# A change to a kernel

A Trainium2 kernel in raw Bass for eight cores. Each change is traced through the code before it is run; then its result is given, and at the end why.

## The inputs

The reference program's inputs, by name, type and shape, before any split over the cores:

~~~text
x: float32 [16, 128, 1024]
ctx_4096: float32 [16, 128, 1024]
L0_xattn_Wq: float32 [1024, 1024]
L0_xattn_bq: float32 [1024]
L0_xattn_Wk: float32 [1024, 256]
L0_xattn_bk: float32 [256]
L0_xattn_Wv: float32 [1024, 256]
L0_xattn_bv: float32 [256]
L0_xattn_Wo: float32 [1024, 1024]
L0_xattn_bo: float32 [1024]
L0_ffn_kernel: bool [1024, 1024]
L0_ffn_scale: float32 []
~~~

## The kernel

This version passes the check below.

~~~python
import concourse.bass as bass
from concourse import mybir
F32 = mybir.dt.float32
F32R = mybir.dt.float32r
F16 = mybir.dt.float16
ALU = mybir.AluOpType
ACT = mybir.ActivationFunctionType
AX = mybir.AxisListType.X
N_CORES = 8
N_BATCH = 16
NB = N_BATCH // N_CORES
P = 128
D = 1024
KC = D // P
TOK = NB * P
HD = 32
NKV = 8
G = 4
U4 = P // HD
J = NKV // U4
KV = NKV * HD
HI, LO = 0, 1
TERMS = ((HI, HI), (HI, LO), (LO, HI))
EPS = 1e-5
SOFTMAX_SCALE = float(HD) ** -0.5
P_EXC = 0.8
N_EXC = round(D * P_EXC)
INHIBIT = -4.0
FFN_UP = 256.0
HALF = D // 2
KVX = TOK + 2 * KV
RAW = 6
PR = 4
N_COLS = J * G + J + KV + 1
KB = 1024
WQ_PAIRS = KC // 2
KVX_CUT = TOK + KV
C_BK, C_BV, C_SCALE = J * G, J * G + J, J * G + J + KV
WQ0_AFTER = (6, 7, 7, 7)
def raw_order():
    order = []
    for k in range(KC):
        order += [("kvx", k, 0, KVX_CUT), ("kvx", k, KVX_CUT, KVX)] if k == 0 else [("kvx", k, 0, KVX)]
        order += [("wq", 0, pair) for pair in range(WQ_PAIRS) if WQ0_AFTER[pair] == k]
    order += [("wq", 1, pair) for pair in range(WQ_PAIRS)] + [("wo", k) for k in range(KC)]
    return order
RAW_CHUNKS = raw_order()
C_WQ1 = RAW_CHUNKS.index(("wq", 1, 0))
C_WO = RAW_CHUNKS.index(("wo", 0))
GROUPS = tuple((b, j) for j in range(J) for b in range(NB))
UNITS = tuple((b, j, u) for b, j in GROUPS for u in range(U4))
N_UNIT = len(UNITS)
FFN_COLS = (((0, HALF), (HALF, D)), ((0, HALF), (HALF, D - P), (D - P, D)))
FFN_FIRST = (0, len(FFN_COLS[0]))
N_WARM = 17
SP_STEPS = (
    ("load_x", 0), ("load_raw", 0), ("load_raw", 1), ("load_raw", 2), ("load_raw", 3), ("load_x", 1),
    ("load_raw", 4), ("load_raw", 5), ("load_raw", 6), ("load_raw", 7), ("load_raw", 9), ("load_raw", 8),
    ("load_cols",), ("load_raw", 10), ("load_raw", 11), ("load_raw", 12), ("load_raw", 13), ("load_raw", 14),
    ("load_raw", 15), ("load_raw", 16), ("load_raw", 17), ("load_raw", 18), ("load_raw", 19), ("load_raw", 20),
    ("turn_v",), ("load_raw", 21), ("load_bo",), ("load_raw", 22), ("load_raw", 23), ("load_raw", 24),
    ("store", 0, 0), ("store", 0, 1), ("store", 1, 0), ("store", 1, 1), ("store", 1, 2),)
POOL_STEPS = (
    ("inv_std", 0), ("split_lo", 3, 0, 1), ("inv_std", 1), ("scale_consts",), ("split_lo", 8, 0, 2),
    ("split_lo", 12, 1, 2), ("split_lo", 13, 0, 2), ("split_lo", 14, 1, 2), ("split_lo", 16, 1, 2),
    ("split_lo", 16, 0, 2), ("split_lo", 17, 1, 2), ("normalise", 0), ("normalise", 1), ("normalise", 2),
    ("normalise", 3), ("split_lo", 17, 0, 2), ("split_lo", 19, 0, 2), ("normalise", 4), ("normalise", 5),
    ("normalise", 6), ("normalise", 7), ("split_lo", 18, 0, 2), ("split_lo", 19, 1, 2), ("normalise", 8),
    ("normalise", 9), ("normalise", 10), ("normalise", 11), ("load_ffn",), ("normalise", 12), ("normalise", 13),
    ("normalise", 14), ("normalise", 15), ("add_bo", 0), ("add_bo", 1), ("inv_std", 2), ("inv_std", 3),)
ACT_STEPS = (
    ("split_hi", 0), ("split_hi", 1), ("split_hi", 2), ("split_hi", 3), ("xt_out", 0), ("split_hi", 4),
    ("split_hi", 5), ("split_hi", 6), ("split_hi", 7), ("split_hi", 9), ("split_hi", 8), ("xt_out", 1),
    ("k_out", 0), ("split_hi", 10), ("split_hi", 11), ("k_out", 1), ("split_hi", 12), ("split_hi", 13),
    ("split_hi", 14), ("q_out", 0, 0), ("split_hi", 15), ("q_out", 0, 1), ("q_out", 0, 2), ("split_hi", 16),
    ("q_out", 0, 3), ("split_hi", 17), ("exps", 0), ("exps", 1), ("exps", 2), ("q_out", 1, 0), ("exps", 3),
    ("q_out", 1, 1), ("split_hi", 19), ("split_hi", 18), ("exps", 4), ("exps", 5), ("exps", 6), ("exps", 7),
    ("y_out", 0), ("q_out", 1, 2), ("q_out", 1, 3), ("split_hi", 20), ("exps", 8), ("exps", 9), ("exps", 10),
    ("exps", 11), ("y_out", 1), ("split_hi", 21), ("split_hi", 23), ("exps", 12), ("exps", 13), ("y_out", 2),
    ("split_hi", 22), ("exps", 14), ("split_hi", 24), ("exps", 15), ("y_out", 3), ("x2t_out", 0),
    ("x2t_out", 1),)
DVE_STEPS = (
    ("x_stats", 0), ("x_norm", 0), ("split_lo", 0, 0, 1), ("split_lo", 1, 0, 1), ("split_lo", 2, 0, 1),
    ("x_stats", 1), ("split_lo", 4, 0, 1), ("split_lo", 5, 0, 1), ("x_norm", 1), ("split_lo", 6, 0, 1),
    ("xt_out", 0), ("split_lo", 7, 0, 1), ("split_lo", 9, 0, 1), ("xt_out", 1), ("split_lo", 8, 1, 2),
    ("split_lo", 10, 0, 1), ("split_lo", 11, 1, 2), ("split_lo", 11, 0, 2), ("v_out", 0),
    ("split_lo", 12, 0, 2), ("split_lo", 14, 0, 2), ("split_lo", 15, 0, 2), ("split_lo", 13, 1, 2),
    ("v_out", 1), ("split_lo", 15, 1, 2), ("row_max", 0), ("row_max", 1), ("row_max", 2), ("recip", 0),
    ("row_max", 3), ("recip", 1), ("recip", 2), ("turn_p", 0), ("recip", 3), ("turn_p", 1), ("turn_p", 2),
    ("row_max", 4), ("row_max", 5), ("turn_p", 3), ("recip", 4), ("row_max", 6), ("row_max", 7), ("recip", 5),
    ("split_lo", 18, 1, 2), ("recip", 6), ("turn_p", 4), ("turn_p", 5), ("recip", 7), ("turn_p", 6),
    ("y_out", 0), ("turn_p", 7), ("row_max", 8), ("row_max", 9), ("split_lo", 20, 0, 2), ("recip", 8),
    ("row_max", 10), ("row_max", 11), ("recip", 9), ("split_lo", 20, 1, 2), ("recip", 10), ("turn_p", 8),
    ("turn_p", 9), ("recip", 11), ("y_out", 1), ("turn_p", 10), ("turn_p", 11), ("row_max", 12),
    ("split_lo", 21, 1, 2), ("row_max", 13), ("split_lo", 23, 0, 2), ("recip", 12), ("row_max", 14),
    ("recip", 13), ("split_lo", 21, 0, 2), ("y_out", 2), ("row_max", 15), ("split_lo", 22, 1, 2),
    ("split_lo", 22, 0, 2), ("split_lo", 24, 0, 2), ("recip", 14), ("turn_p", 12), ("recip", 15),
    ("split_lo", 23, 1, 2), ("turn_p", 13), ("turn_p", 14), ("turn_p", 15), ("split_lo", 24, 1, 2),
    ("x2_out", 0, 0), ("y_out", 3), ("x2_out", 0, 1), ("x2_stats", 0), ("x2_norm", 0), ("x2t_out", 0),
    ("x2_out", 1, 0), ("x2_out", 1, 1), ("x2_stats", 1), ("ffn_out", 0, 0), ("x2_norm", 1), ("x2t_out", 1),
    ("ffn_out", 0, 1), ("ffn_out", 1, 0), ("ffn_out", 1, 1), ("ffn_out", 1, 2),)
PE_STEPS = (
    ("transpose_x", 0), ("kv_chunk", 0), ("kv_chunk", 1), ("kv_chunk", 2), ("kv_chunk", 3), ("kv_chunk", 4),
    ("kv_chunk", 5), ("transpose_x", 1), ("kv_chunk", 6), ("kv_chunk", 7), ("q_steps", 0, 2, 0, 1),
    ("q_steps", 0, 1, 0, 1), ("q_steps", 0, 3, 0, 2), ("q_steps", 0, 2, 1, 2), ("q_steps", 0, 1, 1, 3),
    ("q_steps", 0, 3, 2, 3), ("q_steps", 0, 2, 2, 3), ("q_steps", 0, 0, 0, 2), ("q_steps", 0, 3, 3, 4),
    ("q_steps", 0, 0, 2, 5), ("q_steps", 0, 2, 3, 4), ("q_steps", 0, 1, 3, 5), ("q_steps", 0, 2, 4, 5),
    ("q_steps", 0, 0, 5, 7), ("q_steps", 0, 1, 5, 6), ("q_steps", 0, 0, 7, 8), ("q_steps", 0, 1, 6, 7),
    ("q_steps", 0, 2, 5, 6), ("q_steps", 0, 1, 7, 8), ("q_steps", 0, 2, 6, 8), ("q_steps", 0, 3, 4, 8),
    ("scores", 0), ("q_steps", 1, 0, 0, 2), ("q_steps", 1, 1, 0, 2), ("q_steps", 1, 0, 2, 4),
    ("q_steps", 1, 1, 2, 3), ("q_steps", 1, 0, 4, 7), ("q_steps", 1, 1, 3, 5), ("q_steps", 1, 0, 7, 8),
    ("q_steps", 1, 1, 5, 8), ("q_steps", 1, 2, 0, 2), ("scores", 1), ("q_steps", 1, 2, 2, 5),
    ("q_steps", 1, 3, 0, 1), ("q_steps", 1, 2, 5, 6), ("q_steps", 1, 3, 1, 3), ("attend", 0),
    ("q_steps", 1, 2, 6, 7), ("q_steps", 1, 3, 3, 4), ("q_steps", 1, 2, 7, 8), ("q_steps", 1, 3, 4, 8),
    ("scores", 2), ("project", 0, 0, 0, 1), ("attend", 1), ("project", 0, 1, 0, 1), ("project", 0, 0, 1, 2),
    ("project", 0, 1, 1, 2), ("project", 0, 0, 2, 3), ("project", 0, 1, 2, 3), ("scores", 3),
    ("project", 0, 1, 3, 4), ("project", 0, 0, 3, 4), ("attend", 2), ("project", 1, 0, 0, 3),
    ("project", 1, 1, 0, 1), ("project", 0, 1, 4, 5), ("project", 1, 1, 1, 2), ("project", 1, 0, 3, 4),
    ("project", 0, 0, 4, 7), ("project", 0, 1, 5, 6), ("project", 0, 0, 7, 8), ("project", 0, 1, 6, 7),
    ("project", 1, 1, 2, 3), ("attend", 3), ("project", 1, 1, 3, 4), ("project", 0, 1, 7, 8),
    ("project", 1, 1, 4, 5), ("project", 1, 0, 4, 5), ("project", 1, 1, 5, 7), ("project", 1, 0, 5, 7),
    ("transpose_x2", 0), ("project", 1, 0, 7, 8), ("project", 1, 1, 7, 8), ("ffn", 0, 0, 13),
    ("transpose_x2", 1), ("ffn", 0, 13, 16), ("ffn", 1, 0, 24),)
def nth(table, *step):
    at = table.index(step)
    return sum(other[0] == step[0] for other in table[:at + 1])
def wait(engine, semaphore, count):
    if count > 0:
        engine.wait_ge(semaphore, count)
def attention_ffn(nc, kvx, x, wq, cols, wo, bo, ffn_w, out):
    base = (nc.sbuf_base + 31) // 32 * 32
    R_KVX = base
    R_WQ0 = R_KVX + KC * 2 * KVX * 4
    R_WQ1 = R_WQ0 + 32 * KB
    R_XT = R_WQ1 + 32 * KB
    R_QY = R_XT + 16 * KB
    R_X = R_QY + 16 * KB
    R_PT = R_X + 8 * KB
    R_X2 = R_PT + 8 * KB
    R_RAW = R_X2 + 8 * KB
    R_END = R_RAW + RAW * 4 * KB
    def at(name, shape, dtype, offset):
        return nc.alloc_sbuf_tensor_at(name, shape, dtype, offset=offset)
    cursor = [R_END]
    def const(name, shape, dtype):
        size = 4
        for s in shape[1:]:
            size *= s
        t = at(name, shape, dtype, cursor[0])
        cursor[0] += (size + 31) // 32 * 32
        return t
    kvx_s = at("kvx_s", [P, KC, 2, KVX], F32R, R_KVX)
    wq_s = [at(f"wq_s{j}", [P, WQ_PAIRS, 2, 2, G * P], F32R, r) for j, r in enumerate((R_WQ0, R_WQ1))]
    xt = at("xt", [P, KC, 2, TOK], F32R, R_XT)
    qy = at("qy", [P, J, G, 2, TOK], F32R, R_QY)
    q_s = at("q_s", [P, J, G, 2, TOK], F32, R_QY)
    x_norm_s = [at(f"x_norm{b}", [P, D], F32, R_X + b * 4 * KB) for b in range(NB)]
    pr = [at(f"pr{i}", [P, G, P], F32, R_X + i * 2 * KB) for i in range(PR)]
    pt = [at(f"pt{i}", [P, U4, G, P], F32, r) for i, r in enumerate((R_PT, R_KVX + 40 * KB))]
    raw = [at(f"raw{i}", [P, D], F32, R_RAW + i * 4 * KB) for i in range(RAW)]
    kvx_raw = [at(f"kvx_raw{k}", [P, KVX], F32, R_WQ1 + k * KVX * 4) for k in range(KC)]
    WO_A = 5
    wo_a = at("wo_a", [P, WO_A, 2, D], F32R, R_KVX)
    wo_b = at("wo_b", [P, KC - WO_A, 2, D], F32R, R_WQ0)
    ffn_s = at("ffn_s", [P, KC, D], F16, R_WQ1 + 16 * KB)
    x2 = [at(f"x2_{b}", [P, D], F32, R_X2 + b * 4 * KB) for b in range(NB)]
    xn2 = [at(f"xn2_{b}", [P, D], F32, R_WQ1 + (8 + b * 4) * KB) for b in range(NB)]
    bo_s = at("bo_s", [P, D], F32, R_WQ0 + 24 * KB)
    xnt = [at(f"xnt{b}", [P, 2, KC, P], F16, R_XT + b * 4 * KB) for b in range(NB)]
    v_s = const("v_s", [P, NB, KV], F32)
    v_turned = const("v_turned", [P, U4 - 1, NB, KV], F32)
    k_s = const("k_s", [P, J, TOK], F32)
    ident = const("ident", [P, P], F32)
    cols_s = const("cols_s", [P, N_COLS], F32)
    scale_d = const("scale_d", [P, 1], F32)
    minus_half = const("minus_half", [P, 1], F32)
    st = const("st", [P, 2, 6], F32)
    mv = [const(f"mv{i}", [P, 2], F32) for i in range(2)]
    ve = [const(f"ve{i}", [P, 1], F32) for i in range(2)]
    rstd = [const(f"rstd{i}", [P, 1], F32) for i in range(2)]
    bq_d = const("bq_d", [P, J * G], F32)
    rstd_inh = [const(f"rstd_inh{i}", [P, 1], F32) for i in range(2)]
    nb = [const(f"nb{i}", [P, G], F32) for i in range(U4)]
    sums = [const(f"sums{i}", [P, G], F32) for i in range(2)]
    rsum = [const(f"rsum{i}", [P, G], F32) for i in range(2)]
    assert cursor[0] <= nc.sbuf_usable_end, (cursor[0], nc.sbuf_usable_end)
    y_banks = nc.alloc_psum_tensor("bank6", [P, 2, HALF], F32)
    bank = [nc.alloc_psum_tensor(f"bank{i}", [P, HALF], F32)[:, :] for i in range(6)] + [
        y_banks[:, i, :] for i in range(2)]
    k_bank, v_bank, x_t = bank[0:2], bank[2:4], bank[6:8]
    q_bank = [bank[4:8], [bank[4], bank[5], bank[4], bank[5]]]
    score = bank[0:U4]
    o_bank = [[bank[4], bank[5]], [bank[0], bank[1]]]
    x2t_bank = [[bank[2], bank[3]], [bank[6], bank[7]]]
    ffn_bank = [[bank[4], bank[5]], [bank[2], bank[3], bank[0]]]
    def sem(name):
        return nc.alloc_semaphore(name)
    kvx_loaded = [sem(f"kvx_loaded{i}") for i in range(KC + 1)]
    raw_loaded = [sem(f"raw_loaded{i}") for i in range(RAW)]
    x_loaded = [sem(f"x_loaded{b}") for b in range(NB)]
    out_stored = [sem(f"out_stored{b}") for b in range(NB)]
    const_loaded, bo_loaded, ffn_loaded = sem("const_loaded"), sem("bo_loaded"), sem("ffn_loaded")
    const_made = sem("const_made")
    raw_hi, raw_lo_dve, raw_lo_pool = sem("raw_hi"), sem("raw_lo_dve"), sem("raw_lo_pool")
    kv_done, k_ready, v_ready = sem("kv_done"), sem("k_ready"), sem("v_ready")
    ln_stat, ln_var, ln_ve, ln_rstd, ln_inh = (
        sem("ln_stat"), sem("ln_var"), sem("ln_ve"), sem("ln_rstd"), sem("ln_inh"))
    xn_ready, xt_done, xt_hi, xt_ready = sem("xn_ready"), sem("xt_done"), sem("xt_hi"), sem("xt_ready")
    q_done, q_ready = sem("q_done"), sem("q_ready")
    qk_done, neg_max_ready = sem("qk_done"), sem("neg_max_ready")
    exp_done, rsum_ready, prob_ready = sem("exp_done"), sem("rsum_ready"), sem("prob_ready")
    v_moved, pt_ready, pv_half, pv_done = sem("v_moved"), sem("pt_ready"), sem("pv_half"), sem("pv_done")
    y_hi, y_ready = sem("y_hi"), sem("y_ready")
    xbo_ready, o_done, x2_ready = sem("xbo_ready"), sem("o_done"), sem("x2_ready")
    xn2_ready, x2t_done, x2t_hi, x2t_ready = (
        sem("xn2_ready"), sem("x2t_done"), sem("x2t_hi"), sem("x2t_ready"))
    ffn_done, out_ready = sem("ffn_done"), sem("out_ready")
    N_CONST_MADE = 5
    def raw_part(i, part):
        chunk = RAW_CHUNKS[i]
        if chunk[0] == "kvx":
            _, k, c0, c1 = chunk
            return kvx_s[:, k, part, c0:c1], kvx_raw[k][:, c0:c1]
        slot = raw[slot_use(i) % RAW]
        if chunk[0] == "wq":
            _, j, pair = chunk
            return wq_s[j][:, pair, part, :, :].rearrange("p k c -> p (k c)"), slot[:, :]
        return wo_part(chunk[1], part), slot[:, :]
    def slot_use(i):
        return sum(c[0] != "kvx" for c in RAW_CHUNKS[:i])
    def kvx_count(i):
        return sum(c[0] == "kvx" for c in RAW_CHUNKS[:i])
    def slot_chunk(u):
        return [i for i, c in enumerate(RAW_CHUNKS) if c[0] != "kvx"][u]
    def wo_part(k, part):
        return wo_a[:, k, part, :] if k < WO_A else wo_b[:, k - WO_A, part, :]
    def lo_count(table, i, part):
        pieces = [step for step in table if step[0] == "split_lo"]
        return max((n + 1 for n, (_, chunk, h, halves) in enumerate(pieces)
                    if chunk == i and (part is None or halves == 1 or h == part)), default=0)
    def wait_split(engine, *chunks, part=None):
        wait(engine, raw_lo_pool, max(lo_count(POOL_STEPS, i, part) for i in chunks))
        wait(engine, raw_lo_dve, max(lo_count(DVE_STEPS, i, part) for i in chunks))
    def q_count(j, g):
        return j * G + g + 1
    block = nc.Block()
    with block:
        @block.sync
        def _(sp):
            def load_x(b):
                sp.dma_start(x2[b][:, :], x[b * P:(b + 1) * P, :]).then_inc(x_loaded[b], 16)
            def load_cols():
                sp.dma_start(cols_s[:, :], cols).then_inc(const_loaded, 16)
            def load_raw(i):
                if RAW_CHUNKS[i][0] == "kvx":
                    _, k, c0, c1 = RAW_CHUNKS[i]
                    sp.dma_start(kvx_raw[k][:, c0:c1], kvx[k, :, c0:c1]).then_inc(kvx_loaded[kvx_count(i)], 16)
                else:
                    u = slot_use(i)
                    if u >= RAW:
                        wait_split(sp, slot_chunk(u - RAW))
                    src = wq[RAW_CHUNKS[i][1], RAW_CHUNKS[i][2]] if i < C_WO else wo[RAW_CHUNKS[i][1]]
                    sp.dma_start(raw[u % RAW][:, :], src).then_inc(raw_loaded[u % RAW], 16)
            def turn_v():
                sp.wait_ge(v_ready, NB)
                for t in range(1, U4):
                    cut = P - t * HD
                    sp.dma_start(v_turned[0:cut, t - 1, :, :], v_s[P - cut:P, :, :]).then_inc(v_moved, 16)
                    sp.dma_start(v_turned[cut:P, t - 1, :, :], v_s[0:P - cut, :, :]).then_inc(v_moved, 16)
            def load_bo():
                sp.wait_ge(q_done, G)
                sp.dma_start(bo_s[:, :], bo.partition_broadcast(P)).then_inc(bo_loaded, 16)
            def store(b, i):
                c0, c1 = FFN_COLS[b][i]
                sp.wait_ge(out_ready, FFN_FIRST[b] + i + 1)
                sp.dma_start(out[b * P:(b + 1) * P, c0:c1], x2[b][:, c0:c1]).then_inc(out_stored[b], 16)
            for step, *i in SP_STEPS:
                if step == "load_x":
                    load_x(*i)
                elif step == "load_cols":
                    load_cols()
                elif step == "load_raw":
                    load_raw(*i)
                elif step == "turn_v":
                    turn_v()
                elif step == "load_bo":
                    load_bo()
                elif step == "store":
                    store(*i)
            for b in range(NB):
                sp.wait_ge(out_stored[b], len(FFN_COLS[b]) * 16)
        @block.gpsimd
        def _(pool):
            pool.memset(ident[:, :], 0.0).then_inc(const_made, 1)
            pool.memset(minus_half[:, :], -0.5).then_inc(const_made, 1)
            pool.wait_ge(const_made, 2)
            pool.affine_select(out=ident[:, :], in_=ident[:, :], compare_op=ALU.not_equal, fill=1.0,
                               base=0, pattern=[[-1, P]], channel_multiplier=1).then_inc(const_made, 1)
            def inv_std(i):
                pool.wait_ge(ln_ve, i + 1)
                pool.tensor_tensor(rstd[i % NB][:, :], ve[i % NB][:, :], minus_half[:, :],
                                   ALU.pow).then_inc(ln_rstd, 1)
            def split_lo(i, h, halves):
                lo, whole = raw_part(i, LO)
                hi, _ = raw_part(i, HI)
                width = whole.shape[1] // halves
                cols = slice(h * width, (h + 1) * width)
                pool.wait_ge(raw_hi, nth(ACT_STEPS, "split_hi", i))
                pool.tensor_tensor(lo[:, cols], whole[:, cols], hi[:, cols].bitcast(F32),
                                   ALU.subtract).then_inc(raw_lo_pool, 1)
            def scale_consts():
                pool.wait_ge(const_loaded, 16)
                pool.tensor_scalar(scale_d[:, :], cols_s[:, C_SCALE:C_SCALE + 1], 1.0 / FFN_UP, None,
                                   ALU.mult).then_inc(const_made, 1)
                pool.tensor_scalar(bq_d[:, :], cols_s[:, 0:J * G], SOFTMAX_SCALE, None,
                                   ALU.mult).then_inc(const_made, 1)
            def normalise(n):
                pool.wait_ge(rsum_ready, n + 1)
                pool.tensor_tensor(pr[n % PR][:, :, :], pr[n % PR][:, :, :],
                                   rsum[n % 2][:, :].unsqueeze(2).broadcast_to([P, G, P]),
                                   ALU.mult).then_inc(prob_ready, 1)
            def add_bo(b):
                pool.wait_ge(bo_loaded, 16)
                pool.wait_ge(xn_ready, b + 1)
                pool.tensor_tensor(x2[b][:, :], x2[b][:, :], bo_s[:, :], ALU.add).then_inc(xbo_ready, 1)
            def load_ffn():
                pool.wait_ge(q_done, J * G)
                pool.dma_start(ffn_s[:, :, :], ffn_w.rearrange("(k p) n -> p k n", p=P)).then_inc(ffn_loaded, 16)
            for step, *i in POOL_STEPS:
                if step == "split_lo":
                    split_lo(*i)
                elif step == "inv_std":
                    inv_std(*i)
                elif step == "scale_consts":
                    scale_consts()
                elif step == "normalise":
                    normalise(*i)
                elif step == "load_ffn":
                    load_ffn()
                elif step == "add_bo":
                    add_bo(*i)
        @block.scalar
        def _(act):
            def split_hi(i):
                if RAW_CHUNKS[i][0] == "kvx":
                    act.wait_ge(kvx_loaded[kvx_count(i)], 16)
                else:
                    u = slot_use(i)
                    act.wait_ge(raw_loaded[u % RAW], 16 * (u // RAW + 1))
                if i == C_WQ1:
                    wait_split(act, *[c for c in range(C_WQ1) if RAW_CHUNKS[c][0] == "kvx"])
                if i == C_WO:
                    act.wait_ge(kv_done, J + NB)
                if i == C_WO + WO_A:
                    act.wait_ge(q_done, G)
                hi, whole = raw_part(i, HI)
                act.activation(hi, whole, ACT.Copy).then_inc(raw_hi, 1)
            def xt_out(b):
                for r in range(2):
                    act.wait_ge(xt_done, 2 * b + r + 1)
                    act.activation(xt[:, 4 * r:4 * r + 4, HI, b * P:(b + 1) * P],
                                   x_t[r][:, :].rearrange("p (k t) -> p k t", k=4), ACT.Copy).then_inc(xt_hi, 1)
            def k_out(j):
                act.wait_ge(kv_done, j + 1)
                act.wait_ge(const_loaded, 16)
                act.activation(k_s[:, j, :], k_bank[j][:, 0:TOK], ACT.Identity,
                               bias=cols_s[:, C_BK + j:C_BK + j + 1]).then_inc(k_ready, 1)
            def q_out(j, g):
                act.wait_ge(q_done, q_count(j, g))
                act.wait_ge(const_made, N_CONST_MADE)
                m = j * G + g
                act.activation(q_s[:, j, g, HI, :], q_bank[j][g][:, 0:TOK], ACT.Identity,
                               bias=bq_d[:, m:m + 1]).then_inc(q_ready, 1)
            def exps(n):
                act.wait_ge(neg_max_ready, n + 1)
                wait(act, pt_ready, n - PR + 1)
                wait(act, rsum_ready, n - 1)
                for g in range(G):
                    last = act.activation(pr[n % PR][:, g, :], score[n % U4][:, g * P:(g + 1) * P], ACT.Exp,
                                          bias=nb[n % U4][:, g:g + 1],
                                          accum_out=sums[n % 2][:, g:g + 1])
                last.then_inc(exp_done, 1)
            def y_out(grp):
                b, j = GROUPS[grp]
                act.wait_ge(pv_done, grp + 1)
                act.activation(qy[:, j, :, HI, b * P:(b + 1) * P].rearrange("p g (i q) -> p i g q", i=2),
                               y_banks[:, :, 0:2 * P].rearrange("p i (g q) -> p i g q", g=G),
                               ACT.Copy).then_inc(y_hi, 1)
            def x2t_out(b):
                for r in range(2):
                    act.wait_ge(x2t_done, 2 * b + r + 1)
                    act.activation(xnt[b][:, HI, 4 * r:4 * r + 4, :],
                                   x2t_bank[b][r][:, :].rearrange("p (k t) -> p k t", k=4), ACT.Copy,
                                   scale=FFN_UP).then_inc(x2t_hi, 1)
            for step, *i in ACT_STEPS:
                if step == "split_hi":
                    split_hi(*i)
                elif step == "xt_out":
                    xt_out(*i)
                elif step == "k_out":
                    k_out(*i)
                elif step == "q_out":
                    q_out(*i)
                elif step == "exps":
                    exps(*i)
                elif step == "y_out":
                    y_out(*i)
                elif step == "x2t_out":
                    x2t_out(*i)
        @block.vector
        def _(dve):
            def split_lo(i, h, halves):
                lo, whole = raw_part(i, LO)
                hi, _ = raw_part(i, HI)
                width = whole.shape[1] // halves
                cols = slice(h * width, (h + 1) * width)
                dve.wait_ge(raw_hi, nth(ACT_STEPS, "split_hi", i))
                dve.tensor_tensor(lo[:, cols], whole[:, cols], hi[:, cols].bitcast(F32),
                                  ALU.subtract).then_inc(raw_lo_dve, 1)
            def ln_stats(i, src, h):
                if h == 0:
                    wait(dve, ln_var, i)
                dve.bn_stats(st[:, h, :], src[:, h * HALF:(h + 1) * HALF]).then_inc(ln_stat, 1)
            def ln_aggregate(i):
                b = i % NB
                dve.wait_ge(ln_stat, 2 * i + 2)
                dve.bn_aggr(mv[b][:, :], st[:, :, :].rearrange("p a b -> p (a b)")).then_inc(ln_var, 1)
                dve.wait_ge(ln_var, i + 1)
                dve.tensor_scalar(ve[b][:, :], mv[b][:, 1:2], EPS, float(HD) if i < NB else 1.0,
                                  ALU.add, ALU.mult).then_inc(ln_ve, 1)
            def x_stats(b):
                dve.wait_ge(x_loaded[b], 16)
                for h in range(2):
                    ln_stats(b, x2[b], h)
                ln_aggregate(b)
            def x_norm(b):
                dve.wait_ge(ln_rstd, b + 1)
                dve.tensor_scalar(x_norm_s[b][:, :], x2[b][:, :], mv[b][:, 0:1], rstd[b][:, 0:1],
                                  ALU.subtract, ALU.mult).then_inc(xn_ready, 1)
            def xt_out(b):
                for r in range(2):
                    dve.wait_ge(xt_hi, 2 * b + r + 1)
                    dst = xt[:, 4 * r:4 * r + 4, :, b * P:(b + 1) * P]
                    dve.tensor_tensor(dst[:, :, LO, :], x_t[r][:, :].rearrange("p (k t) -> p k t", k=4),
                                      dst[:, :, HI, :].bitcast(F32), ALU.subtract).then_inc(xt_ready, 1)
            def v_out(b):
                dve.wait_ge(const_loaded, 16)
                dve.wait_ge(kv_done, J + b + 1)
                dve.tensor_tensor(v_s[:, b, :], v_bank[b][:, 0:KV], cols_s[:, C_BV:C_BV + KV],
                                  ALU.add).then_inc(v_ready, 1)
            def row_max(n):
                dve.wait_ge(qk_done, n // U4 + 1)
                dve.tensor_reduce(nb[n % U4][:, :], score[n % U4][:, :].rearrange("p (g k) -> p g k", g=G),
                                  AX, ALU.max, negate=True).then_inc(neg_max_ready, 1)
            def recip(n):
                dve.wait_ge(exp_done, n + 1)
                wait(dve, prob_ready, n - 1)
                dve.reciprocal(rsum[n % 2][:, :], sums[n % 2][:, :]).then_inc(rsum_ready, 1)
            def turn_p(n):
                dve.wait_ge(prob_ready, n + 1)
                wait(dve, pv_done, n // U4 - 1)
                dve.transpose(pt[n // U4 % 2][:, n % U4, :, :], pr[n % PR][:, :, :]).then_inc(pt_ready, 1)
            def y_out(grp):
                b, j = GROUPS[grp]
                dve.wait_ge(y_hi, grp + 1)
                hi, lo = (qy[:, j, :, part, b * P:(b + 1) * P].rearrange("p g (i q) -> p i g q", i=2)
                          for part in (HI, LO))
                dve.tensor_tensor(lo, y_banks[:, :, 0:2 * P].rearrange("p i (g q) -> p i g q", g=G),
                                  hi.bitcast(F32), ALU.subtract).then_inc(y_ready, 1)
            def x2_out(b, h):
                dve.wait_ge(o_done, 2 * b + h + 1)
                dve.wait_ge(xbo_ready, b + 1)
                cols = slice(h * HALF, (h + 1) * HALF)
                dve.tensor_tensor(x2[b][:, cols], o_bank[b][h][:, :], x2[b][:, cols],
                                  ALU.add).then_inc(x2_ready, 1)
                dve.wait_ge(x2_ready, 2 * b + h + 1)
                ln_stats(NB + b, x2[b], h)
            def x2_stats(b):
                ln_aggregate(NB + b)
            def x2_norm(b):
                dve.wait_ge(ln_rstd, NB + b + 1)
                dve.tensor_scalar(rstd_inh[b][:, :], rstd[b][:, :], INHIBIT, None, ALU.mult).then_inc(ln_inh, 1)
                dve.tensor_scalar(xn2[b][:, 0:N_EXC], x2[b][:, 0:N_EXC], mv[b][:, 0:1], rstd[b][:, 0:1],
                                  ALU.subtract, ALU.mult)
                dve.wait_ge(ln_inh, b + 1)
                dve.tensor_scalar(xn2[b][:, N_EXC:D], x2[b][:, N_EXC:D], mv[b][:, 0:1], rstd_inh[b][:, 0:1],
                                  ALU.subtract, ALU.mult).then_inc(xn2_ready, 1)
            def x2t_out(b):
                for r in range(2):
                    dve.wait_ge(x2t_hi, 2 * b + r + 1)
                    dve.scalar_tensor_tensor(
                        out=xnt[b][:, LO, 4 * r:4 * r + 4, :],
                        in0=x2t_bank[b][r][:, :].rearrange("p (k t) -> p k t", k=4), scalar=FFN_UP,
                        in1=xnt[b][:, HI, 4 * r:4 * r + 4, :],
                        op0=ALU.mult, op1=ALU.subtract).then_inc(x2t_ready, 1)
            def ffn_out(b, i):
                dve.wait_ge(ffn_done, FFN_FIRST[b] + i + 1)
                c0, c1 = FFN_COLS[b][i]
                cols = slice(c0, c1)
                dve.scalar_tensor_tensor(out=x2[b][:, cols], in0=ffn_bank[b][i][:, 0:c1 - c0], scalar=scale_d[:, 0:1],
                                         in1=x2[b][:, cols], op0=ALU.mult, op1=ALU.add).then_inc(out_ready, 1)
            for step, *i in DVE_STEPS:
                if step == "split_lo":
                    split_lo(*i)
                elif step == "x_stats":
                    x_stats(*i)
                elif step == "x_norm":
                    x_norm(*i)
                elif step == "xt_out":
                    xt_out(*i)
                elif step == "v_out":
                    v_out(*i)
                elif step == "row_max":
                    row_max(*i)
                elif step == "recip":
                    recip(*i)
                elif step == "turn_p":
                    turn_p(*i)
                elif step == "y_out":
                    y_out(*i)
                elif step == "x2_out":
                    x2_out(*i)
                elif step == "x2_stats":
                    x2_stats(*i)
                elif step == "x2_norm":
                    x2_norm(*i)
                elif step == "x2t_out":
                    x2t_out(*i)
                elif step == "ffn_out":
                    ffn_out(*i)
        @block.tensor
        def _(pe):
            def kv_chunk(k):
                keys = RAW_CHUNKS.index(("kvx", k, 0, KVX if k else KVX_CUT))
                values = keys if k else RAW_CHUNKS.index(("kvx", k, KVX_CUT, KVX))
                def k_product(j, w_part, c_part):
                    return pe.matmul(k_bank[j][:, 0:TOK], kvx_s[:, k, w_part, TOK + j * P:TOK + (j + 1) * P],
                                     kvx_s[:, k, c_part, 0:TOK],
                                     start=k == 0 and (w_part, c_part) == TERMS[0],
                                     stop=k == KC - 1 and (w_part, c_part) == TERMS[-1])
                def v_product(b, c_part, w_part):
                    return pe.matmul(v_bank[b][:, 0:KV], kvx_s[:, k, c_part, b * P:(b + 1) * P],
                                     kvx_s[:, k, w_part, TOK + KV:TOK + 2 * KV],
                                     start=k == 0 and (c_part, w_part) == TERMS[0],
                                     stop=k == KC - 1 and (c_part, w_part) == TERMS[-1])
                pe.wait_ge(raw_hi, nth(ACT_STEPS, "split_hi", keys))
                for j in range(J):
                    k_product(j, *TERMS[0])
                if k:
                    for b in range(NB):
                        v_product(b, *TERMS[0])
                wait_split(pe, keys)
                for j in range(J):
                    for term in TERMS[1:]:
                        last = k_product(j, *term)
                    if k == KC - 1:
                        last.then_inc(kv_done, 1)
                if not k:
                    pe.wait_ge(raw_hi, nth(ACT_STEPS, "split_hi", values))
                    for b in range(NB):
                        v_product(b, *TERMS[0])
                    wait_split(pe, values)
                for b in range(NB):
                    for term in TERMS[1:]:
                        last = v_product(b, *term)
                    if k == KC - 1:
                        last.then_inc(kv_done, 1)
            def transpose_x(b):
                pe.wait_ge(xn_ready, b + 1)
                for r in range(2):
                    wait(pe, xt_ready, 2 * (b - 1) + r + 1)
                    for k in range(4):
                        c = 4 * r + k
                        last = pe.transpose(x_t[r][:, k * P:(k + 1) * P], x_norm_s[b][:, c * P:(c + 1) * P],
                                            ident[:, :])
                    last.then_inc(xt_done, 1)
            def q_steps(j, g, k0, k1):
                for k in range(k0, k1):
                    if k == 0 and j == 1:
                        pe.wait_ge(q_ready, q_count(0, g) if g < 2 else q_count(1, g - 2))
                    chunk = RAW_CHUNKS.index(("wq", j, k // 2))
                    xt_half = 2 * NB - 1 + k // 4
                    pe.wait_ge(raw_hi, nth(ACT_STEPS, "split_hi", chunk))
                    for w_part, x_part in TERMS:
                        if j == 0 and k == 0 and g >= 2 and (w_part, x_part) == TERMS[0]:
                            pe.wait_ge(xt_ready, 2 * NB - 1 + g - 2)
                        if j == 0 and k % 4 == 0 and w_part == HI:
                            pe.wait_ge(xt_hi if x_part == HI else xt_ready, xt_half)
                        if w_part == LO:
                            wait_split(pe, chunk, part=k % 2)
                        last = pe.matmul(q_bank[j][g][:, 0:TOK],
                                         wq_s[j][:, k // 2, w_part, k % 2, g * P:(g + 1) * P], xt[:, k, x_part, :],
                                         start=k == 0 and (w_part, x_part) == TERMS[0],
                                         stop=k == KC - 1 and (w_part, x_part) == TERMS[-1])
                    if k == KC - 1:
                        last.then_inc(q_done, 1)
            def scores(grp):
                b, j = GROUPS[grp]
                for g in range(G):
                    pe.wait_ge(q_ready, q_count(j, g))
                    for u in range(U4):
                        rows = slice(u * HD, (u + 1) * HD)
                        if g == 0 and grp == 0:
                            pe.wait_ge(*((k_ready, u + 1) if u < J else (v_ready, u - J + 1)))
                        elif g == 0:
                            pe.wait_ge(exp_done, U4 * (grp - 1) + u + 1)
                        last = pe.matmul(score[u][:, g * P:(g + 1) * P],
                                         q_s[rows, j, g, HI, b * P:(b + 1) * P],
                                         k_s[rows, j, b * P:(b + 1) * P], start=True, stop=True)
                last.then_inc(qk_done, 1)
            def attend(grp):
                b, j = GROUPS[grp]
                pe.wait_ge(pt_ready, U4 * (grp + 1))
                if grp == 0:
                    pe.wait_ge(q_ready, q_count(0, G - 1))
                    pe.wait_ge(v_moved, 16 * 2 * (U4 - 1))
                wait(pe, y_ready, grp)
                for r in range(2):
                    if r == 1:
                        pe.wait_ge(pv_half, grp + 1)
                    for t in range(U4):
                        for h in range(2):
                            i = 2 * h + r
                            rows = slice(i * HD, (i + 1) * HD)
                            keys = (i + t) % U4 * HD
                            for u in range(U4):
                                cols = slice((j * U4 + u) * HD, (j * U4 + u + 1) * HD)
                                v_rows = v_s[rows, b, cols] if t == 0 else v_turned[rows, t - 1, b, cols]
                                y_tile = y_banks[u * HD:(u + 1) * HD, h, 0:2 * P].rearrange("p (g q) -> p g q", g=G)
                                last = pe.matmul(y_tile[:, :, r * HD:(r + 1) * HD], v_rows,
                                                 pt[grp % 2][rows, u, :, keys:keys + HD],
                                                 start=t == 0, stop=t == U4 - 1)
                    last.then_inc(pv_half if r == 0 else pv_done, 1)
            def project(b, h, k0, k1):
                for k in range(k0, k1):
                    j, g = divmod(k, G)
                    if k == 0:
                        if b == 0:
                            pe.wait_ge(q_ready, q_count(1, 2 + h))
                        else:
                            pe.wait_ge(exp_done, N_UNIT - U4 + h + 1)
                    if g == 0:
                        pe.wait_ge(y_hi, GROUPS.index((b, j)) + 1)
                    pe.wait_ge(raw_hi, nth(ACT_STEPS, "split_hi", C_WO + k))
                    for y_part, w_part in TERMS:
                        if w_part == LO:
                            wait_split(pe, C_WO + k, part=h)
                        if g == 0 and y_part == LO:
                            pe.wait_ge(y_ready, GROUPS.index((b, j)) + 1)
                        last = pe.matmul(o_bank[b][h][:, :], qy[:, j, g, y_part, b * P:(b + 1) * P],
                                         wo_part(k, w_part)[:, h * HALF:(h + 1) * HALF],
                                         start=k == 0 and (y_part, w_part) == TERMS[0],
                                         stop=k == KC - 1 and (y_part, w_part) == TERMS[-1])
                    if k == KC - 1:
                        last.then_inc(o_done, 1)
            def transpose_x2(b):
                pe.wait_ge(xn2_ready, b + 1)
                if b == 0:
                    pe.wait_ge(exp_done, N_UNIT)
                else:
                    pe.wait_ge(y_ready, len(GROUPS))
                for r in range(2):
                    for k in range(4):
                        c = 4 * r + k
                        last = pe.transpose(x2t_bank[b][r][:, k * P:(k + 1) * P],
                                            xn2[b][:, c * P:(c + 1) * P], ident[:, :])
                    last.then_inc(x2t_done, 1)
            def ffn(b, s0, s1):
                for s in range(s0, s1):
                    i, k = divmod(s, KC)
                    c0, c1 = FFN_COLS[b][i]
                    if s == 0:
                        pe.wait_ge(ffn_loaded, 16)
                    if k == 0 and b == 0:
                        pe.wait_ge(x2_ready, i + 1)
                    if k == 0 and (b, i) == (1, 2):
                        pe.wait_ge(x2_ready, 2 * b + 1)
                    if s in (0, 4):
                        pe.wait_ge(x2t_ready, 2 * b + s // 4 + 1)
                    for part in (HI, LO):
                        last = pe.matmul(ffn_bank[b][i][:, 0:c1 - c0], xnt[b][:, part, k, :], ffn_s[:, k, c0:c1],
                                         start=k == 0 and part == HI, stop=k == KC - 1 and part == LO)
                    if k == KC - 1:
                        last.then_inc(ffn_done, 1)
            def warm(n):
                for _ in range(n):
                    pe.transpose(x_t[1][:, 0:P], ident[:, :], ident[:, :])
            pe.wait_ge(const_made, 3)
            warm(N_WARM)
            for step, *i in PE_STEPS:
                if step == "warm":
                    warm(*i)
                elif step == "kv_chunk":
                    kv_chunk(*i)
                elif step == "transpose_x":
                    transpose_x(*i)
                elif step == "q_steps":
                    q_steps(*i)
                elif step == "scores":
                    scores(*i)
                elif step == "attend":
                    attend(*i)
                elif step == "project":
                    project(*i)
                elif step == "transpose_x2":
                    transpose_x2(*i)
                elif step == "ffn":
                    ffn(*i)
def kernel(x, ctx_4096, L0_xattn_Wq, L0_xattn_bq, L0_xattn_Wk, L0_xattn_bk, L0_xattn_Wv, L0_xattn_bv,
           L0_xattn_Wo, L0_xattn_bo, L0_ffn_kernel, L0_ffn_scale):
    import numpy as np
    import concourse.bacc as bacc
    from concourse.bass_utils import run_bass_kernel_spmd
    wq = np.asarray(L0_xattn_Wq).reshape(WQ_PAIRS, 2, P, J, U4, G, HD).transpose(3, 0, 2, 1, 5, 4, 6)
    wo = np.asarray(L0_xattn_Wo).reshape(J, U4, G, HD, D).transpose(0, 2, 1, 3, 4)
    bq = np.asarray(L0_xattn_bq).reshape(J, U4, G, HD).transpose(1, 3, 0, 2).reshape(P, J * G)
    bk = np.asarray(L0_xattn_bk).reshape(J, P).T
    wk = np.asarray(L0_xattn_Wk).reshape(KC, P, KV)
    wv = np.asarray(L0_xattn_Wv).reshape(KC, P, KV)
    shared = {
        "wq": wq.reshape(J, WQ_PAIRS, P, D),
        "cols": np.concatenate([bq, bk, np.broadcast_to(np.asarray(L0_xattn_bv), (P, KV)),
                                np.broadcast_to(np.asarray(L0_ffn_scale), (P, 1))], axis=1),
        "wo": wo.reshape(KC, P, D),
        "bo": np.asarray(L0_xattn_bo),
        "ffn_w": np.asarray(L0_ffn_kernel),
    }
    shared = {n: np.ascontiguousarray(a) for n, a in shared.items()}
    x_cores = np.asarray(x).reshape(N_CORES, TOK, D)
    ctx_cores = np.asarray(ctx_4096).reshape(N_CORES, TOK, D)
    in_maps = []
    for core in range(N_CORES):
        ctx_t = ctx_cores[core].T.reshape(KC, P, TOK)
        in_maps.append({"kvx": np.ascontiguousarray(np.concatenate([ctx_t, wk, wv], axis=2)),
                        "x": np.ascontiguousarray(x_cores[core]), **shared})
    nc = bacc.Bacc("TRN2", target_bir_lowering=False, num_devices=1)
    args = [nc.dram_tensor(n, a.shape, mybir.dt.from_np(a.dtype), kind="ExternalInput").ap()
            for n, a in in_maps[0].items()]
    out = nc.dram_tensor("out", (TOK, D), F32, kind="ExternalOutput").ap()
    attention_ffn(nc, *args, out)
    r = run_bass_kernel_spmd(nc, in_maps, core_ids=list(range(N_CORES)))
    return np.concatenate([np.asarray(r.results[c]["out"]) for c in range(N_CORES)]).reshape(N_BATCH, P, D)
~~~

## The check

Each version is built for the chip and then run in the instruction-level simulator with its race detector on. The run must end, and the outputs must be finite and agree with the reference within bounds. A version can fail by a data race, a semaphore race, a deadlock, NaN or inf, wrong values, a read of memory that it has not written, or a refusal by the build. The simulator fills memory that was never written with NaN and refuses most reads of bytes that still belong to an earlier tile.

## Change 1, to the kernel above

~~~diff
--- before.py
+++ after.py
@@ -85,20 +85,21 @@
     ("xt_out", 0), ("split_lo", 7, 0, 1), ("split_lo", 9, 0, 1), ("xt_out", 1), ("split_lo", 8, 1, 2),
     ("split_lo", 10, 0, 1), ("split_lo", 11, 1, 2), ("split_lo", 11, 0, 2), ("v_out", 0),
     ("split_lo", 12, 0, 2), ("split_lo", 14, 0, 2), ("split_lo", 15, 0, 2), ("split_lo", 13, 1, 2),
-    ("v_out", 1), ("split_lo", 15, 1, 2), ("row_max", 0), ("row_max", 1), ("row_max", 2), ("recip", 0),
+    ("v_out", 1), ("split_lo", 15, 1, 2), ("q_out", 0, 0), ("q_out", 0, 1), ("q_out", 0, 2), ("q_out", 0, 3),
+    ("row_max", 0), ("row_max", 1), ("q_out", 1, 0), ("q_out", 1, 1), ("row_max", 2), ("recip", 0),
     ("row_max", 3), ("recip", 1), ("recip", 2), ("turn_p", 0), ("recip", 3), ("turn_p", 1), ("turn_p", 2),
     ("row_max", 4), ("row_max", 5), ("turn_p", 3), ("recip", 4), ("row_max", 6), ("row_max", 7), ("recip", 5),
     ("split_lo", 18, 1, 2), ("recip", 6), ("turn_p", 4), ("turn_p", 5), ("recip", 7), ("turn_p", 6),
-    ("y_out", 0), ("turn_p", 7), ("row_max", 8), ("row_max", 9), ("split_lo", 20, 0, 2), ("recip", 8),
-    ("row_max", 10), ("row_max", 11), ("recip", 9), ("split_lo", 20, 1, 2), ("recip", 10), ("turn_p", 8),
-    ("turn_p", 9), ("recip", 11), ("y_out", 1), ("turn_p", 10), ("turn_p", 11), ("row_max", 12),
-    ("split_lo", 21, 1, 2), ("row_max", 13), ("split_lo", 23, 0, 2), ("recip", 12), ("row_max", 14),
-    ("recip", 13), ("split_lo", 21, 0, 2), ("y_out", 2), ("row_max", 15), ("split_lo", 22, 1, 2),
-    ("split_lo", 22, 0, 2), ("split_lo", 24, 0, 2), ("recip", 14), ("turn_p", 12), ("recip", 15),
-    ("split_lo", 23, 1, 2), ("turn_p", 13), ("turn_p", 14), ("turn_p", 15), ("split_lo", 24, 1, 2),
-    ("x2_out", 0, 0), ("y_out", 3), ("x2_out", 0, 1), ("x2_stats", 0), ("x2_norm", 0), ("x2t_out", 0),
-    ("x2_out", 1, 0), ("x2_out", 1, 1), ("x2_stats", 1), ("ffn_out", 0, 0), ("x2_norm", 1), ("x2t_out", 1),
-    ("ffn_out", 0, 1), ("ffn_out", 1, 0), ("ffn_out", 1, 1), ("ffn_out", 1, 2),)
+    ("y_out", 0), ("turn_p", 7), ("q_out", 1, 2), ("q_out", 1, 3), ("row_max", 8), ("row_max", 9),
+    ("split_lo", 20, 0, 2), ("recip", 8), ("row_max", 10), ("row_max", 11), ("recip", 9),
+    ("split_lo", 20, 1, 2), ("recip", 10), ("turn_p", 8), ("turn_p", 9), ("recip", 11), ("y_out", 1),
+    ("turn_p", 10), ("turn_p", 11), ("row_max", 12), ("split_lo", 21, 1, 2), ("row_max", 13),
+    ("split_lo", 23, 0, 2), ("recip", 12), ("row_max", 14), ("recip", 13), ("split_lo", 21, 0, 2), ("y_out", 2),
+    ("row_max", 15), ("split_lo", 22, 1, 2), ("split_lo", 22, 0, 2), ("split_lo", 24, 0, 2), ("recip", 14),
+    ("turn_p", 12), ("recip", 15), ("split_lo", 23, 1, 2), ("turn_p", 13), ("turn_p", 14), ("turn_p", 15),
+    ("split_lo", 24, 1, 2), ("x2_out", 0, 0), ("y_out", 3), ("x2_out", 0, 1), ("x2_stats", 0), ("x2_norm", 0),
+    ("x2t_out", 0), ("x2_out", 1, 0), ("x2_out", 1, 1), ("x2_stats", 1), ("ffn_out", 0, 0), ("x2_norm", 1),
+    ("x2t_out", 1), ("ffn_out", 0, 1), ("ffn_out", 1, 0), ("ffn_out", 1, 1), ("ffn_out", 1, 2),)
 PE_STEPS = (
     ("transpose_x", 0), ("kv_chunk", 0), ("kv_chunk", 1), ("kv_chunk", 2), ("kv_chunk", 3), ("kv_chunk", 4),
     ("kv_chunk", 5), ("transpose_x", 1), ("kv_chunk", 6), ("kv_chunk", 7), ("q_steps", 0, 2, 0, 1),
@@ -206,7 +207,7 @@
     ln_stat, ln_var, ln_ve, ln_rstd, ln_inh = (
         sem("ln_stat"), sem("ln_var"), sem("ln_ve"), sem("ln_rstd"), sem("ln_inh"))
     xn_ready, xt_done, xt_hi, xt_ready = sem("xn_ready"), sem("xt_done"), sem("xt_hi"), sem("xt_ready")
-    q_done, q_ready = sem("q_done"), sem("q_ready")
+    q_done, q_half, q_ready = sem("q_done"), sem("q_half"), sem("q_ready")
     qk_done, neg_max_ready = sem("qk_done"), sem("neg_max_ready")
     exp_done, rsum_ready, prob_ready = sem("exp_done"), sem("rsum_ready"), sem("prob_ready")
     v_moved, pt_ready, pv_half, pv_done = sem("v_moved"), sem("pt_ready"), sem("pv_half"), sem("pv_done")
@@ -369,8 +370,8 @@
                 act.wait_ge(q_done, q_count(j, g))
                 act.wait_ge(const_made, N_CONST_MADE)
                 m = j * G + g
-                act.activation(q_s[:, j, g, HI, :], q_bank[j][g][:, 0:TOK], ACT.Identity,
-                               bias=bq_d[:, m:m + 1]).then_inc(q_ready, 1)
+                act.activation(q_s[:, j, g, HI, :], q_bank[j][g][:, TOK:2 * TOK], ACT.Identity,
+                               bias=bq_d[:, m:m + 1]).then_inc(q_half, 1)
             def exps(n):
                 act.wait_ge(neg_max_ready, n + 1)
                 wait(act, pt_ready, n - PR + 1)
@@ -448,6 +449,10 @@
                 dve.wait_ge(kv_done, J + b + 1)
                 dve.tensor_tensor(v_s[:, b, :], v_bank[b][:, 0:KV], cols_s[:, C_BV:C_BV + KV],
                                   ALU.add).then_inc(v_ready, 1)
+            def q_out(j, g):
+                dve.wait_ge(q_half, q_count(j, g))
+                dve.tensor_tensor(q_s[:, j, g, HI, :], q_bank[j][g][:, 0:TOK], q_s[:, j, g, HI, :],
+                                  ALU.add).then_inc(q_ready, 1)
             def row_max(n):
                 dve.wait_ge(qk_done, n // U4 + 1)
                 dve.tensor_reduce(nb[n % U4][:, :], score[n % U4][:, :].rearrange("p (g k) -> p g k", g=G),
@@ -510,6 +515,8 @@
                     xt_out(*i)
                 elif step == "v_out":
                     v_out(*i)
+                elif step == "q_out":
+                    q_out(*i)
                 elif step == "row_max":
                     row_max(*i)
                 elif step == "recip":
@@ -581,17 +588,20 @@
                     chunk = RAW_CHUNKS.index(("wq", j, k // 2))
                     xt_half = 2 * NB - 1 + k // 4
                     pe.wait_ge(raw_hi, nth(ACT_STEPS, "split_hi", chunk))
-                    for w_part, x_part in TERMS:
-                        if j == 0 and k == 0 and g >= 2 and (w_part, x_part) == TERMS[0]:
-                            pe.wait_ge(xt_ready, 2 * NB - 1 + g - 2)
-                        if j == 0 and k % 4 == 0 and w_part == HI:
-                            pe.wait_ge(xt_hi if x_part == HI else xt_ready, xt_half)
-                        if w_part == LO:
-                            wait_split(pe, chunk, part=k % 2)
-                        last = pe.matmul(q_bank[j][g][:, 0:TOK],
-                                         wq_s[j][:, k // 2, w_part, k % 2, g * P:(g + 1) * P], xt[:, k, x_part, :],
-                                         start=k == 0 and (w_part, x_part) == TERMS[0],
-                                         stop=k == KC - 1 and (w_part, x_part) == TERMS[-1])
+                    if j == 0 and k == 0 and g >= 2:
+                        pe.wait_ge(xt_ready, 2 * NB - 1 + g - 2)
+                    if j == 0 and k % 4 == 0:
+                        pe.wait_ge(xt_ready, xt_half)
+                    w = wq_s[j][:, k // 2, :, k % 2, g * P:(g + 1) * P]
+                    def whole():
+                        return pe.matmul(q_bank[j][g][:, :], w[:, HI, :], xt[:, k, :, :].rearrange("p a t -> p (a t)"),
+                                         start=k == 0, stop=k == KC - 1)
+                    if k < KC - 1:
+                        whole()
+                    wait_split(pe, chunk, part=k % 2)
+                    last = pe.matmul(q_bank[j][g][:, 0:TOK], w[:, LO, :], xt[:, k, HI, :], start=False, stop=False)
+                    if k == KC - 1:
+                        last = whole()
                     if k == KC - 1:
                         last.then_inc(q_done, 1)
             def scores(grp):
@@ -684,7 +694,7 @@
                         last.then_inc(ffn_done, 1)
             def warm(n):
                 for _ in range(n):
-                    pe.transpose(x_t[1][:, 0:P], ident[:, :], ident[:, :])
+                    pe.transpose(q_bank[0][1][:, 0:P], ident[:, :], ident[:, :])
             pe.wait_ge(const_made, 3)
             warm(N_WARM)
             for step, *i in PE_STEPS:
~~~

### Trace

1. Hunks in order.
 - `DVE_STEPS`: adds `("q_out", j, g)` eight times. Four come before `row_max 0`, (1,0) and (1,1) come between `row_max 1` and `row_max 2`, and (1,2) and (1,3) come after `turn_p 7`. The rest is re-wrapped.
 - Semaphores: new `q_half`.
 - ACT `q_out`: reads columns `TOK:2 * TOK` of `q_bank[j][g]`, writes `q_s`, and increments `q_half` instead of `q_ready`.
 - DVE `q_out`: new function and dispatch branch. It reads columns `0:TOK` of the bank and `q_s`, writes `q_s`, and increments `q_ready`.
 - PE `q_steps`: three 256-column products become one 512-column `whole()` plus one 256-column low-weight product.
 - `warm`: target moves from `x_t[1]` (bank 7) to `q_bank[0][1]` (bank 5).
 - `ACT_STEPS`, `POOL_STEPS`, `SP_STEPS` and `PE_STEPS` are not in the diff.

2. Arithmetic of `q_steps`. TOK is 256, so `xt[:, k, :, :].rearrange("p a t -> p (a t)")` is 512 contiguous columns, HI then LO. `q_bank[j][g][:, :]` is 512 fp32, which is 2 KiB and one bank. The Trainium skill (PSUM page) caps a matmul output at one bank of 512 fp32, so the size is legal.
 At k=0, `whole()` runs with `start=k == 0` true, clears the bits and writes all 512 columns. The low-weight product then adds to columns 0:256. At k=3, both accumulate. At k=7, the low-weight product comes first, then `last = whole()` with `stop` true, and `then_inc(q_done, 1)` sits on that final matmul.
 Columns 0:256 hold HI·HI + LO·HI and columns 256:512 hold HI·LO. Their sum is the old three-term total. The values are sound.

3. Does the PE read `xt` LO before it is written? With j=0 and k=0 the wait is `xt_ready` ≥ 2·2−1+0 = 3. DVE `xt_out` increments in the order (b0,r0), (b0,r1), (b1,r0), (b1,r1), so 3 covers r=0 of both batches, which is k 0..3. At k=4 the count is 4. Every j=0 row g passes k=0 and k=4 before the later k. For j=1 the earlier PE waits already cover it. `xt_ready` follows `xt_hi`, so HI is there too.

4. Are banks 6 and 7 still being read as `x_t` when g=2 and g=3 start? `pe.wait_ge(xt_ready, 2 * NB - 1 + g - 2)` gives 3 for bank 6 and 4 for bank 7, which are the last DVE reads of each. ACT reads precede those through `xt_hi`. That is closed. Warm-up into bank 5 is followed there only by PE work, and the k=0 `start` overwrites it.

5. The low halves of the weights: `wait_split(pe, chunk, part=k % 2)` stands before the product with `w[:, LO, :]`. The j=0 chunks are 8, 10, 11 and 12. Their DVE splits all precede `("q_out", 0, 0)` in the DVE table, and the Pool splits of 8 and 12 wait only on `split_hi` steps 8 and 12. No loop arises there.

6. The two evacuations of one bank. ACT waits `q_done`, reads, and increments `q_half`. DVE does `dve.wait_ge(q_half, q_count(j, g))` and then reads. The bank therefore never has both readers at once. The increment is on the ACT instruction itself, so it also orders ACT's write of `q_s` before DVE's read. DVE takes one PSUM input and one SBUF input, which is within the one-PSUM-input rule. The PE's reuse of banks 4 and 5 waits on `q_ready`, which now follows both reads. `scores` waits on `q_ready` as well, so it sees the finished `q_s`.

7. Progress for j=0. The PE finishes g=0, 1, 2, 3 in that order, by `("q_steps", 0, 0, 7, 8)`, `(0, 1, 7, 8)`, `(0, 2, 6, 8)` and `(0, 3, 4, 8)`. ACT runs `q_out` 0,0 to 0,3 among split_hi 15 and 16. DVE earlier waits for `split_hi` 15, which ACT issues after `q_out(0,0)`; that ACT step needs only `q_done` ≥ 1 and `const_made`, with nothing from lo 15. Loading chunk 15 (slot use 6) needs chunk 8 split, which is done earlier. So `q_ready` reaches 4, `scores(0)` runs, and `qk_done` is 1.

8. Progress for j=1, the interleaving of ACT and DVE. Is each DVE `q_out` placed so that ACT can reach its own? The ACT table reads `("exps", 0), ("exps", 1), ("exps", 2), ("q_out", 1, 0), ("exps", 3), ("q_out", 1, 1)`. The DVE table now reads `("row_max", 0), ("row_max", 1), ("q_out", 1, 0), ("q_out", 1, 1), ("row_max", 2)`.
 - DVE: `row_max` 0 and 1 pass on `qk_done` ≥ 1 and leave `neg_max_ready` at 2. `q_out(1,0)` then waits `q_half` ≥ 1·4+0+1 = 5.
 - ACT: the four j=0 `q_out` steps leave `q_half` at 4. `exps(0)` and `exps(1)` need `neg_max_ready` 1 and 2, and their other two waits have counts ≤ 0. `exps(2)` needs `neg_max_ready` ≥ 3; its other counts are −1 and 1.
 - The third `neg_max_ready` comes only from `row_max(2)`, behind `q_out(1,0)` on DVE. The fifth `q_half` comes only from ACT `q_out(1,0)`, behind `exps(2)`.

9. Can anything break that cycle? `neg_max_ready` is incremented only in `row_max`, and `q_half` only in ACT `q_out`. Each block issues its table in order, and a `wait_ge` holds everything behind it on that engine. ACT is held at `exps(2)` with 2 against 3, and DVE at `q_out(1,0)` with 4 against 5. The PE can go on to finish q (1,0) and (1,1), then stops at `("q_steps", 1, 2, 0, 2)`, where `q_ready` ≥ 5 is wanted and 4 is present. Timing does not matter.

10. Later pair, for completeness: DVE `q_out(1,1)` would also precede `row_max(3)`, while ACT runs `exps(3)` before `q_out(1,1)`. That is the same cycle again. The pair (1,2) and (1,3) follows `turn_p 7` on DVE and `exps 7` and `y_out 0` on ACT, which is consistent.

11. Weighing. Steps 2 to 6 show no race, no bank conflict, no unwritten read and no illegal operand before that point. The cycle in step 8 is certain on every schedule and comes before any output is stored. The forecast is that the run stops with ACT, DVE, and then PE, SP and Pool waiting for ever.

Verdict before the run: it deadlocks (chance of passing: 2 in 100).

### Result

The version deadlocked.

~~~text
DeadlockException: Deadlock detected!
simulate(): machine quiescent with 23 timeline(s) still parked — deadlock:
  core 0 I-1152: parked on SemWait { wait: SyncWait { sync_type: semaphore, id: 140, ant_name: Some("q_ready"), wait_mode: sem_ge_imm, wait_value: Some(5), wait_reg: None }, receive_overhead_ns: 12 }
  core 0 I-163: parked on SemWait { wait: SyncWait { sync_type: semaphore, id: 125, ant_name: Some("raw_lo_pool"), wait_mode: sem_ge_imm, wait_value: Some(9), wait_reg: None }, receive_overhead_ns: 0 }
  core 0 I-211: parked on SemWait { wait: SyncWait { sync_type: semaphore, id: 144, ant_name: Some("rsum_ready"), wait_mode: sem_ge_imm, wait_value: Some(1), wait_reg: None }, receive_overhead_ns: 35 }
[cut]
~~~

## Trying a fix

Step 8 found this fault: q_out(1,0) on DVE and exps(2) on ACT wait for each other. The message's q_ready wait for 5 is the PE's in q_steps(1,2,0,2). Both j=1 steps need later DVE places; step 10's pair needs recip 1 first as well as row_max 3.

~~~diff
--- before.py
+++ after.py
@@ -87,6 +87,6 @@
     ("split_lo", 12, 0, 2), ("split_lo", 14, 0, 2), ("split_lo", 15, 0, 2), ("split_lo", 13, 1, 2),
     ("v_out", 1), ("split_lo", 15, 1, 2), ("q_out", 0, 0), ("q_out", 0, 1), ("q_out", 0, 2), ("q_out", 0, 3),
-    ("row_max", 0), ("row_max", 1), ("q_out", 1, 0), ("q_out", 1, 1), ("row_max", 2), ("recip", 0),
-    ("row_max", 3), ("recip", 1), ("recip", 2), ("turn_p", 0), ("recip", 3), ("turn_p", 1), ("turn_p", 2),
+    ("row_max", 0), ("row_max", 1), ("row_max", 2), ("recip", 0), ("row_max", 3), ("recip", 1),
+    ("q_out", 1, 0), ("q_out", 1, 1), ("recip", 2), ("turn_p", 0), ("recip", 3), ("turn_p", 1), ("turn_p", 2),
     ("row_max", 4), ("row_max", 5), ("turn_p", 3), ("recip", 4), ("row_max", 6), ("row_max", 7), ("recip", 5),
     ("split_lo", 18, 1, 2), ("recip", 6), ("turn_p", 4), ("turn_p", 5), ("recip", 7), ("turn_p", 6),
~~~

Before q_out(1,0), DVE now supplies neg_max_ready 4 and rsum_ready 2, enough for exps(2) and exps(3), so ACT reaches both of its evacuations. They still precede row_max(4), so the PE gets q_ready 5 before scores(1) and 6 before attend(0). No count changes. The (1,2) and (1,3) pair follows y_out(0) on both engines. The remaining risk is a race or value error that the early stop hid; the bank and buffer handovers recount cleanly. Chance of passing: 93 in 100.

The patched version passed the check.

The run confirms that the reordered DVE table ends the deadlock and that the values agree; the patched version was not run on a chip. The patch cures the fault and keeps both evacuation halves. As in change 1, `recip(2)`, `turn_p(0)` and what follows them on DVE stand behind `q_out(1,1)`, so also behind the PE's sixth `q_done`. No other pair needs mending: (1,2) and (1,3) are placed consistently.

## Why change 1 failed

The deciding rule is in the code: each engine issues its table in order, and a `wait_ge` holds everything behind it. A count that one engine waits for must not lie behind another engine's wait that only a later step of the first engine can release.

Before the change, ACT's `q_out` incremented `q_ready` itself, and DVE depended on it only through the PE. `row_max(2)` and `row_max(3)` need only `scores(0)`, which of the `q_out` steps needs only the four j=0 ones, so ACT could run `exps(2)` and `exps(3)` before its own `q_out(1,0)` and `q_out(1,1)`.

The Trainium skill's page on debugging hangs names unsatisfiable semaphore waits as a cause, so a chip would hang too (not run).

The trace in hindsight. Step 8 decided it, and step 9 closed it by finding that each semaphore has one incrementing place behind the other engine's wait. Step 8 also gives the second count in `exps(2)` correctly as 1, on `rsum_ready`; that wait could not be met either, since `recip(0)` lies behind DVE's `q_out(1,0)` as well. Step 10 named a second cycle, `q_out(1,1)` against `exps(3)`; the patched version does not have it. Its pass also shows that the doubled columns of `q_steps` and the two reads of one bank satisfy the check, as steps 2 to 6 held.

To carry over. When an engine's step is split so that a second engine finishes it through a new semaphore, compare the two engines' step tables in order. Confirm that nothing the first engine must wait for before its half stands behind the second engine's wait.
